# A change to a kernel

A Trainium2 kernel in raw Bass. Each change is traced through the code before it is run; then its result is given, and at the end why.

## The inputs

The reference program's inputs, by name, type and shape:

~~~text
x: float32 [16, 112, 256]
ctx_768: float32 [16, 375, 192]
L0_xattn_Wq1: float32 [256, 1024]
L0_xattn_Wk1: float32 [256, 1024]
L0_xattn_Wv1: float32 [256, 1024]
L0_xattn_Wo1: float32 [1024, 256]
L0_xattn_bo1: float32 [256]
L0_xattn_Wq2: float32 [256, 1024]
L0_xattn_Wk2: float32 [192, 1024]
L0_xattn_Wv2: float32 [192, 1024]
L0_xattn_Wo2: float32 [1024, 256]
L0_xattn_bo2: float32 [256]
L0_xattn_Wp: float32 [256, 2048]
L0_xattn_bp: float32 [2048]
L0_xattn_Wf: float32 [1024, 256]
L0_xattn_bf: float32 [256]
L0_xattn_g1: float32 [256]
L0_xattn_b1: float32 [256]
L0_xattn_g2: float32 [256]
L0_xattn_b2: float32 [256]
L0_xattn_g3: float32 [256]
L0_xattn_b3: float32 [256]
L1_xattn_Wq: float32 [256, 256]
L1_xattn_bq: float32 [256]
L1_xattn_Wk: float32 [192, 256]
L1_xattn_bk: float32 [256]
L1_xattn_Wv: float32 [192, 256]
L1_xattn_bv: float32 [256]
L1_xattn_Wo: float32 [256, 256]
L1_xattn_bo: float32 [256]
L1_xattn_ln_g: float32 [256]
L1_xattn_ln_b: float32 [256]
L1_xattn_W1: float32 [256, 1024]
L1_xattn_b1: float32 [1024]
L1_xattn_W2: float32 [1024, 256]
L1_xattn_b2: float32 [256]
~~~

## The kernel

This version passes the check below. Parts that the changes do not touch are left out, as marked.

~~~python
from contextlib import ExitStack
import concourse.bass as bass
from concourse import mybir
F32 = mybir.dt.float32
F32R = mybir.dt.float32r
ALU = mybir.AluOpType
ACT = mybir.ActivationFunctionType
AX = mybir.AxisListType
B, N, D = 16, 112, 256
S, C = 375, 192
H = 16
NP = H // 2
DH = 64
INNER = H * DH
DL = D // H
FF = 4 * D
KT = D // 128
ST = 126
NS = 3
SP = NS * ST
CR = C - 128
GB = 4
NG = B // GB
GT = GB * N
EPS = 1e-5
LAG = 3
PS = 4
def f32(ap):
    return ap.bitcast(F32)
# ... lines 30 to 32 left out
    sb = lambda name, shape, dt=F32: ctx.enter_context(nc.sbuf_tensor(name, shape, dt))
    k.x = sb("x_tokens", [N, 1 + B + GB, D])
    k.ident = sb("ident", [128, 128])
    k.stage = sb("w_stage", [128, 3, 2048])
    k.ctx_raw = sb("ctx", [ST, NS, C])
    k.vrows = sb("vector_rows", [NCOL, 128])
    k.consts = sb("vector_columns", [128, NCOL])
    k.bcast = sb("bias_rows", [N, 3, D])
    k.half = sb("minus_half", [N, GB])
    k.eps = sb("eps", [N, GB])
    k.ones = sb("ones", [128, 1])
    k.psum = ctx.enter_context(nc.psum_tensor("banks", [128, 8, 512], F32))
    k.bank = [k.psum[:, i, :] for i in range(8)]
    k.sem = lambda name: ctx.enter_context(nc.semaphore(name))
# ... lines 47 to 79 left out
    def __init__(self, nc, sb, sem, p, src, gain, shift, norm=True):
# ... lines 81 to 85 left out
        self.xh = sb(p + "ln_out", [N, GB, D])
        self.yf = sb(p + "xT", [128, KT, GT])
        self.hi = sb(p + "xT_hi", [128, KT, GT], F32R)
        self.lo = sb(p + "xT_lo", [128, KT, GT], F32R)
# ... lines 90 to 94 left out
        self.norm_done = sem(p + "ln_norm_done")
        self.turned = sem(p + "ln_turned")
        self.full_done = sem(p + "ln_full_done")
        self.hi_done = sem(p + "ln_hi_done")
        self.lo_done = sem(p + "ln_lo_done")
# ... lines 100 to 128 left out
    def pe_turn(self, nc, pe, k, g, banks):
        for b in range(GB):
            pe.wait_ge(self.norm_done, g * GB + b + 1)
            for t in range(KT):
                nc.tensor.transpose(banks[t][:, b * N:(b + 1) * N], self.xh[:, b, t * 128:(t + 1) * 128],
                                    k.ident[0:N, 0:N]).then_inc(self.turned, 1)
# ... lines 135 to 163 left out
def mm3(nc, out, wh, wl, xh, xl, kt, last=True):
    for t in range(kt):
        nc.tensor.matmul(out, wh(t), xh(t), start=(t == 0), stop=False)
        nc.tensor.matmul(out, wh(t), xl(t), start=False, stop=False)
        ins = nc.tensor.matmul(out, wl(t), xh(t), start=False, stop=(t == kt - 1))
    return ins
def self_attention(nc, k, a, nxt):
    with ExitStack() as ctx:
        sb = lambda name, shape, dt=F32: ctx.enter_context(nc.sbuf_tensor("A_" + name, shape, dt))
        sem = phase_semaphores(k, 0)
        wh = [sb(f"w{w}_hi", [128, KT, INNER], F32R) for w in "qkv"]
        wl = [sb(f"w{w}_lo", [128, KT, INNER], F32R) for w in "qkv"]
        wo = sb("wo", [128, NP, D])
        gb_rows = sb("gain_shift_rows", [2 * KT, 128])
        first_gb = sb("gain_shift", [128, 2 * KT])
        ln = LN(nc, sb, sem, "", k.x, first_gb[:, 0:KT], first_gb[:, KT:2 * KT])
# ... lines 180 to 184 left out
        oT = sb("oT", [128, NP, N])
        nm = sb("neg_max", [N, 2, 2, 4])
        sm = sb("sums", [N, 2, 2, 4])
        rc = sb("rsums", [N, 2, 2, 4])
        tmp = sb("attn_out", [N, D])
        SB, TB = k.psum[:, 0:4, :], k.bank[4:6]
        OB, YB = k.bank[6], k.bank[7]
        wo_in, w_hi, w_lo, wv_lo = sem("wo_in"), sem("w_hi"), sem("w_lo"), sem("wv_lo")
        gb_in, gb_turned, gb_set = sem("gain_shift_in"), sem("gain_shift_turned"), sem("gain_shift_set")
        init = sem("init")
        qk_mm, q_out, k_out = sem("qk_mm"), sem("q_out"), sem("k_out")
        v_mm, v_act, v_dve = sem("v_mm"), sem("v_act"), sem("v_dve")
        s_done, max_done, exp_done = sem("scores_done"), sem("max_done"), sem("exp_done")
        rcp_done, norm_done, t_done = sem("rcp_done"), sem("norm_done"), sem("turned")
        pt_act, pt_dve, av_done, o_out = sem("probsT_act"), sem("probsT_dve"), sem("av_done"), sem("oT_out")
        y_done, y_out, x_done = sem("y_done"), sem("y_out"), sem("x_done")
        STEPS = 2 * GB
        EXP0, PT0, O0, Y0, X0 = 16, 1, 1, 1, 1
# ... lines 203 to 263 left out
            def queries(g, u):
                act.wait_ge(qk_mm, g * 2 * NP + 2 * u + 1)
                nc.scalar.activation(q[:, u, :], SB[:, 0, 0:GT], ACT.Copy, scale=DH ** -0.5).then_inc(q_out, 1)
# ... lines 267 to 272 left out
            def pt_evac(i):
                act.wait_ge(t_done, 2 * i + 1)
                nc.scalar.activation(PT[:, 0, :, :].rearrange("p u n -> p (u n)"), TB[0][0:N, 0:4 * N], ACT.Copy
                                     ).then_inc(pt_act, 1)
# ... lines 277 to 331 left out
            def keys(g, u):
                dve.wait_ge(qk_mm, g * 2 * NP + 2 * u + 2)
                nc.vector.tensor_copy(kk[:, u, :], SB[:, 1, 0:GT]).then_inc(k_out, 1)
# ... lines 335 to 346 left out
            def pt_evac(i):
                dve.wait_ge(t_done, 2 * i + 2)
                nc.vector.tensor_copy(PT[:, 1, :, :].rearrange("p u n -> p (u n)"), TB[1][0:N, 0:4 * N]
                                      ).then_inc(pt_dve, 1)
# ... lines 351 to 357 left out
            def x_update(t):
                dve.wait_ge(y_out, Y0 + t + 1)
                xt = k.x[:, bass.ds(t, 1), :].rearrange("p a d -> p (a d)")
                nc.vector.tensor_tensor(xt, xt, tmp[:, :], ALU.add).then_inc(x_done, 1)
# ... lines 362 to 428 left out
            def turn(i, par):
                pe.wait_ge(pt_act, i + PT0)
                pe.wait_ge(pt_dve, i + PT0)
                for j in range(2):
                    pe.wait_ge(norm_done, 2 * i + j + 1)
                    for u in range(4):
                        ins = nc.tensor.transpose(TB[j][0:N, u * N:(u + 1) * N], P[:, par, j, u, :], k.ident[0:N, 0:N])
                    ins.then_inc(t_done, 1)
# ... lines 437 to 464 left out
            def new_values(g, n):
                b, c = n // 2, slice(512 * (n % 2), 512 * (n % 2 + 1))
                tok = slice(b * N, (b + 1) * N)
                mm3(nc, (OB, YB)[n % 2][0:N, :], lambda t: ln.hi[:, t, tok], lambda t: ln.lo[:, t, tok],
                    lambda t: wh[2][:, t, c], lambda t: wl[2][:, t, c], KT).then_inc(v_mm, 1)
# ... lines 470 to 529 left out
def mm5(nc, out, lh, rh, turned):
    (w, wl), (c0, c0l, c1) = (rh, lh) if turned else (lh, rh)
    passes = [(w[0], c0), (w[0], c0l), (wl[0], c0), (w[1], c1), (wl[1], c1)]
    for i, (x, y) in enumerate(passes):
        ins = nc.tensor.matmul(out, y if turned else x, x if turned else y, start=(i == 0), stop=(i == 4))
    return ins
# ... lines 536 to 542 left out
        self.T = sb("ctxT", [128, 3, SP], F32R)
        self.loaded = sem("ctx_loaded")
        self.turned = sem("ctx_turned")
        self.hi_done = sem("ctx_hi_done")
        self.lo_done = sem("ctx_lo_done")
# ... lines 548 to 579 left out
def cross_attention(nc, k, a, nxt):
    with ExitStack() as ctx:
        sb = lambda name, shape, dt=F32: ctx.enter_context(nc.sbuf_tensor("B_" + name, shape, dt))
        sem = phase_semaphores(k, 1)
        wqh, wkh, wvh = [sb(f"w{w}_hi", [128, 2, INNER], F32R) for w in "qkv"]
        wql, wkl, wvl = [sb(f"w{w}_lo", [128, 2, INNER], F32R) for w in "qkv"]
        wo = sb("wo", [128, NP, D])
        ln = LN(nc, sb, sem, "", k.x, k.consts[:, 5:7], k.consts[:, 7:9])
# ... lines 588 to 596 left out
        oT = sb("oT", [128, NP, N])
        nm = sb("neg_max", [N, PS, 2])
        sm = sb("sums", [N, PS, 2])
        rc = sb("rsums", [N, PS, 2])
        tmp = sb("attn_out", [N, D])
        SB, TB, OB, YB, PJ = k.bank[0:2], k.bank[2:4], k.bank[4], k.bank[5], k.bank[6:8]
        wo_in, w_hi, w_lo, wv_lo, init = sem("wo_in"), sem("w_hi"), sem("w_lo"), sem("wv_lo"), sem("init")
        q_mm, q_act, q_dve, qh_done, ql_done = sem("q_mm"), sem("q_act"), sem("q_dve"), sem("qh"), sem("ql")
        k_mm, k_hi, k_lo = sem("k_mm"), sem("k_hi_done"), sem("k_lo_done")
        v_mm, v_out = sem("v_mm"), sem("v_out")
        s_done, max_done, exp_done = sem("scores_done"), sem("max_done"), sem("exp_done")
        rcp_done, norm_done, t_done = sem("rcp_done"), sem("norm_done"), sem("turned")
        pt_act, pt_dve, av_done, o_out = sem("probsT_act"), sem("probsT_dve"), sem("av_done"), sem("oT_out")
        y_half, y_done, y_out, x_done = sem("y_half_done"), sem("y_done"), sem("y_out"), sem("x_done")
        EXP0, NORM0, T0, PT0, AV0, O0, Y0 = 2, NP - 1, PS + NP - LAG, 1 + NP - LAG, 2 + NP - LAG - 1, 1 + 1, 1
# ... lines 612 to 652 left out
        def _(act):
# ... lines 654 to 670 left out
            def pt_evac(t, u):
                act.wait_ge(t_done, PS + (t + 1) * NP + u + 1)
                act.wait_ge(av_done, (t + 1) * NP + u + 1)
                nc.scalar.activation(PT[:, u % 2, 0, :, :].rearrange("p s n -> p (s n)"), TB[0][0:ST, 0:NS * N],
                                     ACT.Copy).then_inc(pt_act, 1)
# ... lines 676 to 680 left out
            def keys(t, u, bank):
                act.wait_ge(k_mm, t * NP + u + 1)
                nc.scalar.activation(kh[:, u, :], bank[:, 0:SP], ACT.Copy).then_inc(k_hi, 1)
# ... lines 684 to 716 left out
        def _(dve):
# ... lines 718 to 753 left out
            def pt_evac(t, u):
                dve.wait_ge(t_done, PS + (t + 1) * NP + u + 1)
                dve.wait_ge(av_done, (t + 1) * NP + u + 1)
                nc.vector.tensor_copy(PT[:, u % 2, 1, :, :].rearrange("p s n -> p (s n)"), TB[1][0:ST, 0:NS * N]
                                      ).then_inc(pt_dve, 1)
            def keys(t, u, bank):
                dve.wait_ge(k_hi, t * NP + u + 1)
                nc.vector.tensor_tensor(kl[:, u, :], bank[:, 0:SP], f32(kh[:, u, :]), ALU.subtract).then_inc(k_lo, 1)
            def x_update(t):
                dve.wait_ge(y_done, t + 2)
                dve.wait_ge(x_done, t + 1)
                nc.vector.tensor_tensor(tmp[:, :], YB[0:N, 0:D], k.bcast[:, 1, :], ALU.add).then_inc(y_out, 1)
                dve.wait_ge(y_out, Y0 + t + 2)
                xt = k.x[:, bass.ds(t + 1, 1), :].rearrange("p a d -> p (a d)")
                nc.vector.tensor_tensor(xt, xt, tmp[:, :], ALU.add).then_inc(x_done, 1)
# ... lines 769 to 799 left out
        def _(pe):
# ... lines 801 to 807 left out
            def keys(t, u, bank):
                m = slice(128 * u, 128 * (u + 1))
                mm5(nc, bank[:, 0:SP], ([wkh[:, i, m] for i in range(2)], [wkl[:, i, m] for i in range(2)]),
                    cx.cols(slice(0, SP)), False).then_inc(k_mm, 1)
            def new_values(t, u):
                h, s = u // NS, u % NS
                n = slice(512 * h, 512 * (h + 1))
                mm5(nc, PJ[1][0:ST, :], cx.cols(slice(ST * s, ST * (s + 1))),
                    ([wvh[:, i, n] for i in range(2)], [wvl[:, i, n] for i in range(2)]), True).then_inc(v_mm, 1)
            def scores(t, u):
# ... lines 818 to 827 left out
            def turn(t, u):
# ... lines 829 to 836 left out
            def values(t, u):
# ... lines 838 to 852 left out
            def project(t, part):
# ... lines 854 to 912 left out
def feed_forward(nc, k, a, nxt, p, gated, load_out, wp_raw, wf_raw, wp_name, wf_name, cols, src, gain, shift):
    with ExitStack() as ctx:
        sb = lambda name, shape, dt=F32: ctx.enter_context(nc.sbuf_tensor(p + name, shape, dt))
        sem = phase_semaphores(k, 0)
# ... lines 917 to 921 left out
        ln = LN(nc, sb, sem, "", src, gain, shift)
        hi, lo = [[b, sb("xT_odd" + n, [128, KT, GT], F32R)] for b, n in ((ln.hi, "_hi"), (ln.lo, "_lo"))]
# ... lines 924 to 928 left out
        AB, GBK, YB, TB = k.bank[0:2], k.bank[2:4], k.bank[4:6], k.bank[6:8]
# ... lines 930 to 932 left out
        yT_done, y_turned, x_done = sem("yT_done"), sem("y_turned"), sem("x_done")
# ... lines 934 to 1004 left out
        def _(dve):
# ... lines 1006 to 1031 left out
            with dve.Fori(0, NG // 2) as pair:
                for odd in range(2):
# ... lines 1034 to 1054 left out
                    for i in range(GB // 2):
                        dve.wait_ge(y_turned, g * GB + 2 * i + 2)
                        xt = k.x[:, bass.ds(g * GB + 2 * i + 1, 2), :].rearrange("p a d -> p (a d)")
# ... lines 1058 to 1108 left out
def narrow_attention(nc, k, a, nxt):
    with ExitStack() as ctx:
        sb = lambda name, shape, dt=F32: ctx.enter_context(nc.sbuf_tensor("D_" + name, shape, dt))
        sem = phase_semaphores(k, 1)
        MT, SLOTS = H // 4, 2 * D
        wqh, wql = [sb(f"wq_{n}", [128, 2, SLOTS], F32R) for n in ("hi", "lo")]
        wkh, wkl = [sb(f"wk_{n}", [128, 2, D], F32R) for n in ("hi", "lo")]
        wvh, wvl = [sb(f"wv_{n}", [128, 2, D], F32R) for n in ("hi", "lo")]
        wo = sb("wo", [128, MT, D])
        ln = LN(nc, sb, sem, "", k.x, None, None, norm=False)
        bq, bk = k.consts[:, 45:49], k.consts[:, 49:51]
        ctx_full = sb("ctx_full", [128, 2, SP])
        ctxT = sb("ctxT", [128, 2, 3, SP], F32R)
        qg = sb("q_group", [128, MT, GT])
        qh = sb("q_hi", [128, MT, N], F32R)
        ql = sb("q_lo", [128, MT, N], F32R)
        kf = sb("k_full", [128, SP])
        kh = sb("k_hi", [128, 2, SP], F32R)
        kl = sb("k_lo", [128, 2, SP], F32R)
        v = sb("v", [ST, 2, NS, H, 2, DL])
# ... lines 1129 to 1134 stand in the diff
        sm = sb("sums", [N, 2, H])
        rc = sb("rsums", [N, H])
        rce = sb("rsums_wide", [N, H, 32])
        bqs = sb("bq_scaled", [128, MT])
        SB, TB = k.psum[:, 0:4, :], k.psum[:, 4:6, :]
        OB, PJ = k.bank[6], k.bank[7]
# ... lines 1141 to 1157 stand in the diff
        def _(sp):
            sp.dma_start(bv[:, :, :].rearrange("p h d -> p (h d)"),
                         a["L1_xattn_bv"].rearrange("(o n) -> o n", o=1).to_broadcast([ST, D])).then_inc(bv_in, 16)
            wos = a["L1_xattn_Wo"].rearrange("(c j s d) n -> j d c s n", c=2, j=4, s=2)
            for j in range(4):
                for r in range(2):
                    for c in range(2):
                        at = 32 * j + DL * r
                        sp.dma_start(wo[at:at + DL, 2 * c:2 * c + 2, :], wos[j, :, c, :, :]).then_inc(wo_in, 16)
# ... lines 1167 to 1178 stand in the diff
            for w in (wqh, wql):
                nc.gpsimd.memset(f32(w[:, :, :].rearrange("p t n -> p (t n)")), 0.0).then_inc(wq_zero, 1)
            nc.gpsimd.memset(k.y[:, 1 + B:1 + B + GB, :], 0.0).then_inc(k.ypad_set, 1)
            nc.gpsimd.memset(P[:, :, :, :], 0.0).then_inc(init, 1)
            nc.gpsimd.memset(PT[:, :, :], 0.0).then_inc(init, 1)
            nc.gpsimd.memset(v[:, 1, :, :, 0, :].rearrange("p s h d -> p (s h) d"), 0.0).then_inc(init, 1)
# ... lines 1185 to 1188 left out
            def queries_split(g, t, b, m):
                nc.gpsimd.tensor_tensor(qh[:, m, :], qg[:, m, b * N:(b + 1) * N],
                                        k.ones[:, :].to_broadcast([128, N]), ALU.mult).then_inc(qh_done, 1)
                pool.wait_ge(qh_done, t * MT + m + 1)
                nc.gpsimd.tensor_tensor(ql[:, m, :], qg[:, m, b * N:(b + 1) * N], f32(qh[:, m, :]),
                                        ALU.subtract).then_inc(ql_done, 1)
            def keys_split(n, c):
                pool.wait_ge(k_out, n + 1)
                nc.gpsimd.tensor_tensor(kh[:, c, :], kf[:, :], k.ones[:, :].to_broadcast([128, SP]), ALU.mult
                                        ).then_inc(k_hi, 1)
# ... lines 1199 to 1223 stand in the diff
                    for m in range(MT):
                        if m == 1:
# ... lines 1226 to 1251 stand in the diff
            act.wait_ge(wq_zero, 2)
            for t in range(2):
                to = wqh[:, t, :].rearrange("p (c s j r d) -> p c s j r d", c=2, s=2, j=4, r=2)
                raw = raws["q"][:, t, :].rearrange("p (c j s d) -> p c j s d", c=2, j=4, s=2)
                for s in range(2):
                    nc.scalar.activation(to[:, :, s, :, s, :], raw[:, :, :, s, :], ACT.Copy).then_inc(w_hi, 1)
            act.wait_ge(k.w_in["L1_xattn_Wv"], CONTEXT_LOADS)
            nc.scalar.activation(wvh[:, :, :], raws["v"], ACT.Copy).then_inc(w_hi, 1)
# ... lines 1260 to 1266 stand in the diff
            def exps(i, t, odd, m, half):
                act.wait_ge(max_done, 2 * i + half + 1)
                for j in range(2 * half, 2 * half + 2):
                    nc.scalar.activation(P[:, m % 2, j, 0:S], SB[0:N, j, 0:S], ACT.Exp, bias=nm[:, m % 2, j:j + 1],
                                         accum_out=sm[:, odd, 4 * m + j:4 * m + j + 1]).then_inc(exp_done, 1)
            def keys(n, c):
                act.wait_ge(k_mm, n + 1)
# ... lines 1274 to 1284 stand in the diff
                                     ).then_inc(q_act, 1)
            act.wait_ge(k_mm, 1)
            nc.scalar.activation(kf[:, :], PJ[:, 0:SP], ACT.Identity, bias=bk[:, 0:1]).then_inc(k_out, 1)
# ... lines 1288 to 1337 stand in the diff
                to = wql[:, t, :].rearrange("p (c s j r d) -> p c s j r d", c=2, s=2, j=4, r=2)
                hi = f32(wqh[:, t, :]).rearrange("p (c s j r d) -> p c s j r d", c=2, s=2, j=4, r=2)
                raw = raws["q"][:, t, :].rearrange("p (c j s d) -> p c j s d", c=2, j=4, s=2)
                for s in range(2):
                    nc.vector.tensor_tensor(to[:, :, s, :, s, :], raw[:, :, :, s, :], hi[:, :, s, :, s, :], ALU.subtract
                                            ).then_inc(w_lo, 1)
# ... lines 1344 to 1355 stand in the diff
                dve.wait_ge(t_done, 2 * i + 2)
                nc.vector.tensor_copy(PT[:, 2:4, :], TB[0:ST, :, 0:NS * N]).then_inc(pt_dve, 1)
            def two_values(n, odd, bank):
                dve.wait_ge(v_mm, n)
                nc.vector.tensor_copy(v[:, odd, 0:2, :, 0, :], bank[0:ST, 0:2 * D].rearrange("p (s h d) -> p s h d", s=2, d=DL)
                                      ).then_inc(v_out, 1)
            def last_values(n, odd, bank):
                dve.wait_ge(v_mm, n)
                nc.vector.tensor_copy(v[:, odd, 2, :, 0, :], bank[0:ST, 0:D].rearrange("p (h d) -> p h d", d=DL)
                                      ).then_inc(v_out, 1)
            def rsums(t, odd):
                dve.wait_ge(exp_done, EXP0 + 16 * t)
# ... lines 1368 to 1457 stand in the diff
                          ([wvh[:, i, :] for i in range(2)], [wvl[:, i, :] for i in range(2)]), True)
                if s:
                    ins.then_inc(v_mm, 1)
            def queries(m, bank):
                n = slice(128 * m, 128 * (m + 1))
                mm3(nc, bank[:, 0:GT], lambda t: wqh[:, t, n], lambda t: wql[:, t, n],
                    lambda t: ln.hi[:, t, :], lambda t: ln.lo[:, t, :], KT).then_inc(q_mm, 1)
            def scores(t, m):
# ... lines 1466 to 1468 left out
                for p, (x, y) in enumerate(((qh, kh), (qh, kl), (ql, kh))):
                    for j in range(4):
                        r = slice(32 * j, 32 * j + 32)
                        ins = nc.tensor.matmul(SB[0:N, j, 0:SP], x[r, m, :], y[r, m // 2, :], start=(p == 0),
                                               stop=(p == 2), tile_position=(32 * j, 0))
                ins.then_inc(s_done, 1)
            def turn(m, half):
                for j in range(2):
                    for s in range(NS):
# ... lines 1478 to 1483 stand in the diff
                        h = 8 * (m // 2) + 2 * j + m % 2
                        ins = nc.tensor.matmul(OB[32 * j:32 * j + 32, m * N:(m + 1) * N],
                                               v[:, odd, s, h, :, :].rearrange("p r d -> p (r d)"),
# ... lines 1487 to 1608 stand in the diff
        resident(nc, ctx, k)
        k.shared = ({}, {})
        k.c_in, k.rows_in, k.out_done = k.sem("vectors_in"), k.sem("rows_in"), k.sem("out_done")
        k.x_in, k.w_in = [k.sem(f"x_in{i}") for i in range(2)], {w: k.sem(f"{w}_in") for w in WEIGHTS}
        k.half_set, k.ident_set, k.pad_set = k.sem("half_set"), k.sem("ident_set"), k.sem("pad_set")
# ... lines 1614 to 1674 left out
~~~

## The check

Each version is built for the chip and then run in the instruction-level simulator with its race detector on. The run must end, and the outputs must be finite and agree with the reference within bounds. A version can fail by a data race, a semaphore race, a deadlock, NaN or inf, wrong values, a read of memory that it has not written, or a refusal by the build. The simulator fills memory that was never written with NaN and refuses most reads of bytes that still belong to an earlier tile.

## Change 1, to the kernel above

~~~diff
--- before.py
+++ after.py
@@ -1129,6 +1129,7 @@
         bv = sb("bv_rows", [ST, H, DL])
         P = sb("probs", [N, 2, 4, SP])
         PT = sb("probsT", [ST, 4, NS * N])
+        o_raw = sb("o_raw", [128, MT * N])
         oT = sb("oT", [128, MT * N])
         rbs = sb("rsums_turned", [128, MT * N])
         nm = sb("neg_max", [N, 2, 4])
@@ -1141,17 +1142,19 @@
         wo_in, w_hi, w_lo, init, wq_zero = sem("wo_in"), sem("w_hi"), sem("w_lo"), sem("init"), sem("wq_zeroed")
         q_mm, q_act, q_dve, qh_done, ql_done = sem("q_mm"), sem("q_act"), sem("q_dve"), sem("qh"), sem("ql")
         c_loaded, c_turned = sem("ctx_loaded"), sem("ctx_turned")
-        c_act, c_dve = sem("ctx_out_act"), sem("ctx_out_dve")
+        c_out, l_out = sem("ctx_out"), sem("ln_pairs_out")
         c_hi, c_lo = sem("ctx_hi_done"), sem("ctx_lo_done")
         k_mm, k_out, k_hi, k_lo = sem("k_mm"), sem("k_out"), sem("k_hi_done"), sem("k_lo_done")
         v_mm, v_out, bv_in, bv_set = sem("v_mm"), sem("v_out"), sem("bv_in"), sem("bv_set")
         s_done, max_done, exp_done = sem("scores_done"), sem("max_done"), sem("exp_done")
         t_done, pt_act, pt_dve = sem("turned"), sem("probsT_act"), sem("probsT_dve")
-        rcp_done, rce_done, rb_mm, rb_out = sem("rcp_done"), sem("rcp_wide"), sem("rsums_mm"), sem("rsums_out")
+        rcp_done, rce_done, rb_mm = sem("rcp_done"), sem("rcp_wide"), sem("rsums_mm")
+        rb_act, rb_dve, raw_out = sem("rsums_out_act"), sem("rsums_out_dve"), sem("o_raw_out")
         av_done, o_out = sem("av_done"), sem("oT_out")
         y_done, y_out = sem("y_done"), sem("y_out")
         x_done, bqs_set = sem("x_done"), sem("bq_scaled")
-        S0, EXP0, PT0, Y0 = 4, 4, 1, 1
+        EXP0, Y0 = 4, 1
+        SPARE = NS * N
         CTX_LOADS = Context.LOADS
         block = ctx.enter_context(nc.Block(no_gpsimd_drain=True))
         @block.sync
@@ -1167,12 +1170,12 @@
             nxt(sp)
             clear_semaphores(sp, k, 0)
             with sp.Fori(1, B) as t:
-                sp.wait_ge(c_turned, t)
+                sp.wait_ge(c_turned, NS * t)
                 load_context(sp, k.ctx_raw, a["ctx_768"], t, c_loaded)
             for n in range(2):
-                sp.wait_ge(c_turned, B + n)
+                sp.wait_ge(c_turned, NS * (B + n))
                 load_context(sp, k.ctx_raw, a["ctx_768"], 0, c_loaded)
-            sp.wait_ge(c_turned, B + 2)
+            sp.wait_ge(c_turned, NS * (B + 2))
             sp.wait_ge(ln.lo_done, (NG + 1) * KT)
         @block.gpsimd
         def _(pool):
@@ -1199,25 +1202,33 @@
                 pool.wait_ge(k_hi, n + 1)
                 nc.gpsimd.tensor_tensor(kl[:, c, :], kf[:, :], f32(kh[:, c, :]), ALU.subtract).then_inc(k_lo, 1)
             def context_split(t, odd):
-                pool.wait_ge(c_act, t)
-                pool.wait_ge(c_dve, t)
+                pool.wait_ge(c_out, NS * t)
                 nc.gpsimd.tensor_tensor(ctxT[:, odd, 0, :], ctx_full[:, 0, :], k.ones[:, :].to_broadcast([128, SP]),
                                         ALU.mult).then_inc(c_hi, 1)
-                nc.gpsimd.tensor_tensor(ctxT[0:CR, odd, 2, :], ctx_full[0:CR, 1, :],
-                                        k.ones[0:CR, :].to_broadcast([CR, SP]), ALU.mult).then_inc(c_hi, 1)
+                nc.gpsimd.tensor_tensor(ctxT[:, odd, 2, :], ctx_full[:, 1, :], k.ones[:, :].to_broadcast([128, SP]),
+                                        ALU.mult).then_inc(c_hi, 1)
                 pool.wait_ge(c_hi, 2 * t + 1)
                 nc.gpsimd.tensor_tensor(ctxT[:, odd, 1, :], ctx_full[:, 0, :], f32(ctxT[:, odd, 0, :]), ALU.subtract
                                         ).then_inc(c_lo, 1)
                 pool.wait_ge(c_hi, 2 * t + 2)
                 pool.wait_ge(c_lo, 2 * t + 1)
-                nc.gpsimd.tensor_tensor(ctxT[CR:128, odd, 2, :], ctx_full[0:CR, 1, :], f32(ctxT[0:CR, odd, 2, :]),
+                nc.gpsimd.tensor_tensor(ctxT[0:CR, odd, 2, :], ctx_full[CR:128, 1, :], f32(ctxT[CR:128, odd, 2, :]),
                                         ALU.subtract).then_inc(c_lo, 1)
                 pool.wait_ge(c_lo, 2 * t + 2)
+            def o_scaled(t):
+                pool.wait_ge(raw_out, t + 1)
+                pool.wait_ge(rb_dve, t + 1)
+                pool.wait_ge(rb_act, t + 1)
+                nc.gpsimd.tensor_tensor(oT[:, :], o_raw[:, :], rbs[:, :], ALU.mult).then_inc(o_out, 1)
+            def x_update(t):
+                pool.wait_ge(y_out, Y0 + t + 1)
+                xt = k.x[:, bass.ds(t, 1), :].rearrange("p a d -> p (a d)")
+                yt = k.y[:, bass.ds(t, 1), :].rearrange("p a d -> p (a d)")
+                nc.gpsimd.tensor_tensor(xt, xt, yt, ALU.add).then_inc(x_done, 1)
             keys_split(0, 0)
             for m in range(MT):
                 pool.wait_ge((q_act, q_dve)[m % 2], m // 2 + 1)
                 queries_split(0, 0, 0, m)
-            context_split(1, 1)
             with pool.Fori(0, NG) as g:
                 for b in range(GB):
                     t = g * GB + b
@@ -1226,26 +1237,32 @@
                             keys_split(2 * t + 1, 1)
                         if m == 3:
                             keys_split(2 * t + 2, 0)
-                        pool.wait_ge(s_done, S0 + 4 * t + m + 1)
+                        pool.wait_ge(s_done, 4 * t + m + 1)
                         if b == 3:
-                            pool.wait_ge((q_act, q_dve, q_dve, q_act)[m], 2 * g + 3 + (m >= 2))
+                            pool.wait_ge((q_dve, q_act)[m % 2], 2 * g + 3 + m // 2)
                         queries_split(g, t + 1, (b + 1) % GB, m)
+                        if m == 0:
+                            context_split(t + 1, 1 - b % 2)
+                        if m == 1:
+                            o_scaled(t)
                         if m == 3:
-                            context_split(t + 2, b % 2)
+                            x_update(t)
                         if b == 2 and m < KT:
-                            pool.wait_ge(ln.full_done, (g + 1) * KT + m + 1)
+                            pool.wait_ge(l_out, GB * (g + 1))
                             nc.gpsimd.tensor_tensor(ln.hi[:, m, :], ln.yf[:, m, :], k.ones[:, :].to_broadcast([128, GT]),
                                                     ALU.mult).then_inc(ln.hi_done, 1)
                         if b == 2 and m >= KT:
                             pool.wait_ge(ln.hi_done, (g + 1) * KT + m - KT + 1)
                             nc.gpsimd.tensor_tensor(ln.lo[:, m - KT, :], ln.yf[:, m - KT, :], f32(ln.hi[:, m - KT, :]),
                                                     ALU.subtract).then_inc(ln.lo_done, 1)
+            o_scaled(B)
+            x_update(B)
         @block.scalar
         def _(act):
             raws = {w: k.stage[:, 2, 512 * i:512 * (i + 1)].rearrange("p (t n) -> p t n", t=2) for i, w in enumerate("qkv")}
-            act.wait_ge(c_turned, 1)
+            act.wait_ge(c_turned, NS)
             nc.scalar.activation(ctxT[:, 0, 0, :], PJ[:, 0:SP], ACT.Copy).then_inc(c_hi, 1)
-            nc.scalar.activation(ctxT[0:CR, 0, 2, :], OB[0:CR, 0:SP], ACT.Copy).then_inc(c_hi, 1)
+            nc.scalar.activation(ctxT[CR:128, 0, 2, :], OB[CR:128, 0:SP], ACT.Copy).then_inc(c_hi, 1)
             act.wait_ge(k.w_in["L1_xattn_Wk"], CONTEXT_LOADS)
             nc.scalar.activation(wkh[:, :, :], raws["k"], ACT.Copy).then_inc(w_hi, 1)
             act.wait_ge(k.w_in["L1_xattn_Wq"], 16)
@@ -1260,7 +1277,6 @@
             ln.act_full(nc, act, 0, (TB[:, 0, :], TB[:, 1, :]))
             ln.act_round(nc, act, 0)
             act.sem_inc(exp_done, EXP0)
-            act.sem_inc(pt_act, PT0)
             def pt_evac(i):
                 act.wait_ge(t_done, 2 * i + 1)
                 nc.scalar.activation(PT[:, 0:2, :], TB[0:ST, :, 0:NS * N], ACT.Copy).then_inc(pt_act, 1)
@@ -1274,11 +1290,17 @@
                 act.wait_ge(k_lo, n)
                 nc.scalar.activation(kf[:, :], PJ[:, 0:SP], ACT.Identity, bias=bk[:, c:c + 1]).then_inc(k_out, 1)
             def rsums(t):
-                act.wait_ge(rb_mm, t + 1)
-                nc.scalar.activation(rbs[:, :], TB[:, 0, 0:MT * N], ACT.Copy).then_inc(rb_out, 1)
-            def context_out(t, bank):
-                act.wait_ge(c_turned, t + 1)
-                nc.scalar.activation(ctx_full[:, 0, :], bank[:, 0:SP], ACT.Copy).then_inc(c_act, 1)
+                act.wait_ge(rb_mm, 2 * t + 2)
+                nc.scalar.activation(rbs[:, 2 * N:4 * N].rearrange("p (j n) -> p j n", j=2), TB[:, :, SPARE:SPARE + N],
+                                     ACT.Copy).then_inc(rb_act, 1)
+            def raw_values(t):
+                act.wait_ge(av_done, 4 * t + 1)
+                nc.scalar.activation(o_raw[:, :], OB[:, 0:MT * N], ACT.Copy).then_inc(raw_out, 1)
+            def context_out(t, s):
+                act.wait_ge(c_turned, NS * t + s + 1)
+                act.wait_ge(c_lo, 2 * t)
+                nc.scalar.activation(ctx_full[:, :, ST * s:ST * (s + 1)], TB[:, :, SPARE:SPARE + ST], ACT.Copy
+                                     ).then_inc(c_out, 1)
             def queries(n, m, bank):
                 act.wait_ge(q_mm, n)
                 nc.scalar.activation(qg[:, m, :], bank[:, 0:GT], ACT.Identity, bias=bqs[:, m:m + 1], scale=DL ** -0.5
@@ -1288,50 +1310,50 @@
             act.wait_ge(bqs_set, 1)
             queries(1, 0, SB[:, 0, :])
             queries(3, 2, SB[:, 2, :])
-            context_out(1, PJ)
+            act.wait_ge(c_turned, NS + 2)
+            nc.scalar.activation(ctx_full[:, :, 0:2 * ST], TB[:, :, 0:2 * ST], ACT.Copy).then_inc(c_out, 2)
             with act.Fori(0, NG) as g:
                 for b in range(GB):
                     t = g * GB + b
                     for m in range(MT):
                         i = 4 * t + m
-                        if b == 1 and m == 0:
-                            ln.act_full(nc, act, g + 1, (TB[:, 0, :], TB[:, 1, :]))
-                        if b == 3 and m == 0:
-                            act.wait_ge(ql_done, 4 * t + 1)
-                            queries(g * MT + 5, 0, TB[:, 0, :])
+                        pt_evac(i)
+                        if m == 0:
+                            context_out(t + 1, 2)
                         if m == 1:
                             rsums(t)
-                        if b == 3 and m == 2:
-                            act.wait_ge(ql_done, 4 * t + 4)
-                            queries(g * MT + 8, 3, TB[:, 1, :])
-                        if m == 3:
-                            context_out(t + 2, TB[:, 0, :])
-                        pt_evac(i)
+                            raw_values(t)
+                        if m >= 2:
+                            context_out(t + 2, m - 2)
                         exps(i, t, b % 2, m, 0)
+                        if m % 2 == 0 and b == 3:
+                            keys(2 * t + 1 + m // 2, 1 - m // 2)
                         exps(i, t, b % 2, m, 1)
-                        if m == 0:
-                            keys(2 * t + 1, 1)
-                        if m == 2:
-                            keys(2 * t + 2, 0)
+                        if m % 2 == 0 and b != 3:
+                            keys(2 * t + 1 + m // 2, 1 - m // 2)
+                        if m % 2 and b == 3:
+                            act.wait_ge(ql_done, 4 * t + m + 1)
+                            queries(g * MT + MT + m + 1, m, PJ)
             pt_evac(4 * B)
+            context_out(B + 1, 2)
             rsums(B)
+            raw_values(B)
         @block.vector
         def _(dve):
-            dve.sem_inc(pt_dve, PT0)
             dve.sem_inc(y_out, Y0)
             nc.vector.tensor_scalar(bqs[:, :], bq, DL ** -0.5, None, ALU.mult).then_inc(bqs_set, 1)
             for b in range(GB):
                 ln.dve_norm(nc, dve, 0, b, True)
             dve.wait_ge(c_hi, 2)
             nc.vector.tensor_tensor(ctxT[:, 0, 1, :], PJ[:, 0:SP], f32(ctxT[:, 0, 0, :]), ALU.subtract).then_inc(c_lo, 1)
-            nc.vector.tensor_tensor(ctxT[CR:128, 0, 2, :], OB[0:CR, 0:SP], f32(ctxT[0:CR, 0, 2, :]), ALU.subtract
+            nc.vector.tensor_tensor(ctxT[0:CR, 0, 2, :], OB[CR:128, 0:SP], f32(ctxT[CR:128, 0, 2, :]), ALU.subtract
                                     ).then_inc(c_lo, 1)
             for w in (wkl, wvl):
-                nc.vector.memset(f32(w[CR:128, 1, :]), 0.0).then_inc(init, 1)
+                nc.vector.memset(f32(w[0:CR, 1, :]), 0.0).then_inc(init, 1)
             raws = {w: k.stage[:, 2, 512 * i:512 * (i + 1)].rearrange("p (t n) -> p t n", t=2) for i, w in enumerate("qkv")}
             dve.wait_ge(w_hi, 1)
             nc.vector.tensor_tensor(wkl[:, 0, :], raws["k"][:, 0, :], f32(wkh[:, 0, :]), ALU.subtract)
-            nc.vector.tensor_tensor(wkl[0:CR, 1, :], raws["k"][0:CR, 1, :], f32(wkh[0:CR, 1, :]), ALU.subtract
+            nc.vector.tensor_tensor(wkl[CR:128, 1, :], raws["k"][CR:128, 1, :], f32(wkh[CR:128, 1, :]), ALU.subtract
                                     ).then_inc(w_lo, 1)
             dve.wait_ge(w_hi, 5)
             for t in range(2):
@@ -1344,12 +1366,12 @@
             ln.dve_rest(nc, dve, 0)
             dve.wait_ge(w_hi, 6)
             nc.vector.tensor_tensor(wvl[:, 0, :], raws["v"][:, 0, :], f32(wvh[:, 0, :]), ALU.subtract)
-            nc.vector.tensor_tensor(wvl[0:CR, 1, :], raws["v"][0:CR, 1, :], f32(wvh[0:CR, 1, :]), ALU.subtract
+            nc.vector.tensor_tensor(wvl[CR:128, 1, :], raws["v"][CR:128, 1, :], f32(wvh[CR:128, 1, :]), ALU.subtract
                                     ).then_inc(w_lo, 1)
             nc.vector.memset(sm[:, 1, :], 1.0).then_inc(init, 1)
             def maxima(i, m, half):
                 if half == 0:
-                    dve.wait_ge(s_done, S0 + i + 1)
+                    dve.wait_ge(s_done, i + 1)
                 nc.vector.tensor_reduce(nm[:, m % 2, 2 * half:2 * half + 2], SB[0:N, 2 * half:2 * half + 2, 0:S], AX.X,
                                         ALU.max, negate=True).then_inc(max_done, 1)
             def pt_evac(i):
@@ -1368,90 +1390,71 @@
                 nc.vector.reciprocal(rc[:, :], sm[:, odd, :]).then_inc(rcp_done, 1)
                 dve.wait_ge(rcp_done, t + 1)
                 nc.vector.tensor_copy(rce[:, :, :], rc[:, :].unsqueeze(2).to_broadcast([N, H, 32])).then_inc(rce_done, 1)
-            def o_scaled(t):
-                dve.wait_ge(rb_out, t + 1)
-                dve.wait_ge(av_done, 4 * t + 2)
-                nc.vector.tensor_tensor(oT[:, :], OB[:, 0:MT * N], rbs[:, :], ALU.mult).then_inc(o_out, 1)
-            def context_out(t, bank):
-                dve.wait_ge(c_turned, t + 1)
-                nc.vector.tensor_copy(ctx_full[0:CR, 1, :], bank[0:CR, 0:SP]).then_inc(c_dve, 1)
+            def rsums_out(t):
+                dve.wait_ge(rb_mm, 2 * t + 1)
+                nc.vector.tensor_copy(rbs[:, 0:2 * N].rearrange("p (j n) -> p j n", j=2), TB[:, :, SPARE:SPARE + N]
+                                      ).then_inc(rb_dve, 1)
+            def tokens_turned(g, b):
+                dve.wait_ge(ln.turned, (g * GB + b + 1) * KT)
+                dve.wait_ge(ln.lo_done, g * KT)
+                nc.vector.tensor_copy(ln.yf[:, :, b * N:(b + 1) * N], TB[:, :, SPARE:SPARE + N]).then_inc(l_out, 1)
             def y_update(t):
                 dve.wait_ge(y_done, t + 1)
                 yt = k.y[:, bass.ds(t, 1), :].rearrange("p a d -> p (a d)")
-                nc.vector.tensor_tensor(yt, PJ[0:N, 0:D], k.bcast[:, 2, :], ALU.add).then_inc(y_out, 1)
-            def x_update(t):
-                dve.wait_ge(y_out, Y0 + t + 1)
-                xt = k.x[:, bass.ds(t, 1), :].rearrange("p a d -> p (a d)")
-                yt = k.y[:, bass.ds(t, 1), :].rearrange("p a d -> p (a d)")
-                nc.vector.tensor_tensor(xt, xt, yt, ALU.add).then_inc(x_done, 1)
+                nc.vector.tensor_tensor(yt, PJ[0:N, D:2 * D], k.bcast[:, 2, :], ALU.add).then_inc(y_out, 1)
             def queries(n, m, bank):
                 dve.wait_ge(q_mm, n)
                 nc.vector.tensor_scalar(qg[:, m, :], bank[:, 0:GT], bq[:, m:m + 1], DL ** -0.5, ALU.add, ALU.mult
                                         ).then_inc(q_dve, 1)
             two_values(1, 0, OB)
-            last_values(2, 0, TB[:, 0, :])
+            last_values(2, 0, PJ)
             queries(2, 1, SB[:, 1, :])
             queries(4, 3, SB[:, 3, :])
-            context_out(1, TB[:, 1, :])
-            dve.wait_ge(v_out, 2)
+            dve.wait_ge(v_out, 1)
             nc.vector.memset(OB[:, 0:MT * N], 0.0).then_inc(init, 1)
             with dve.Fori(0, NG) as g:
                 for b in range(GB):
                     t = g * GB + b
                     for m in range(MT):
                         i = 4 * t + m
-                        if m == 0 and b != 3:
+                        if m == 0:
                             rsums(t, 1 - b % 2)
-                        if m == 0 and b == 3:
-                            dve.wait_ge(ql_done, 4 * t + 2)
-                            queries(g * MT + 6, 1, TB[:, 1, :])
-                        if m == 1 and b == 3:
-                            dve.wait_ge(ql_done, 4 * t + 3)
-                            queries(g * MT + 7, 2, TB[:, 1, :])
-                        if m == 1:
-                            o_scaled(t)
-                        if m == 2:
-                            last_values(2 * (t + 2), 1 - b % 2, TB[:, 0, :])
-                        if m == 3:
-                            context_out(t + 2, TB[:, 1, :])
                         maxima(i, m, 0)
                         maxima(i, m, 1)
                         pt_evac(i)
-                        if m == 0 and b == 3:
-                            rsums(t, 1 - b % 2)
+                        if m == 0:
+                            rsums_out(t)
+                        if b == 0 and m == 3:
+                            tokens_turned(g + 1, 0)
+                        if b == 1 and m >= 1:
+                            tokens_turned(g + 1, m)
                         if m == 1:
                             two_values(2 * (t + 1) + 1, 1 - b % 2, PJ)
                         if m == 3:
+                            last_values(2 * (t + 2), 1 - b % 2, PJ)
                             y_update(t)
-                            x_update(t)
                         if b == 0:
                             ln.dve_norm(nc, dve, g + 1, m)
+                        if m % 2 == 0 and b == 3:
+                            dve.wait_ge(ql_done, 4 * t + m + 1)
+                            queries(g * MT + MT + m + 1, m, PJ)
             rsums(B, 1)
             pt_evac(4 * B)
-            o_scaled(B)
+            rsums_out(B)
             y_update(B)
-            x_update(B)
         @block.tensor
         def _(pe):
-            def context_turn(banks):
-                for s in range(NS):
-                    cols = slice(ST * s, ST * (s + 1))
-                    nc.tensor.transpose(banks[0][:, cols], k.ctx_raw[:, s, 0:128], k.ident[0:ST, 0:ST])
-                    ins = nc.tensor.transpose(banks[1][0:CR, cols], k.ctx_raw[:, s, 128:C], k.ident[0:ST, 0:ST])
-                ins.then_inc(c_turned, 1)
+            def context_turn(s, a_out, b_out):
+                nc.tensor.transpose(a_out, k.ctx_raw[:, s, 0:128], k.ident[0:ST, 0:ST])
+                nc.tensor.transpose(b_out, k.ctx_raw[:, s, C - 128:C], k.ident[0:ST, 0:ST]).then_inc(c_turned, 1)
             pe.wait_ge(k.first_ctx_in[1], CTX_LOADS)
-            context_turn((PJ, OB))
+            for s in range(NS):
+                context_turn(s, PJ[:, ST * s:ST * (s + 1)], OB[:, ST * s:ST * (s + 1)])
             ln.pe_turn(nc, pe, k, 0, (TB[:, 0, :], TB[:, 1, :]))
-            pe.sem_inc(s_done, S0)
-            def keys(odd, c, lo, hi):
+            def keys(odd, c):
                 n = slice(128 * c, 128 * (c + 1))
-                hs, ls, mix = [ctxT[:, odd, i, :] for i in range(3)]
-                passes = [(wkh[:, 0, n], hs), (wkh[:, 0, n], ls), (wkl[:, 0, n], hs), (wkh[:, 1, n], mix),
-                          (wkl[:, 1, n], mix)]
-                for p in range(lo, hi):
-                    ins = nc.tensor.matmul(PJ[:, 0:SP], passes[p][0], passes[p][1], start=(p == 0), stop=(p == 4))
-                if hi == 5:
-                    ins.then_inc(k_mm, 1)
+                mm5(nc, PJ[:, 0:SP], ([wkh[:, i, n] for i in range(2)], [wkl[:, i, n] for i in range(2)]),
+                    [ctxT[:, odd, i, :] for i in range(3)], False).then_inc(k_mm, 1)
             def new_values(odd, s, out):
                 n = slice(ST * s, ST * (s + 1))
                 ins = mm5(nc, out, [ctxT[:, odd, i, n] for i in range(3)],
@@ -1478,6 +1481,17 @@
                         ins = nc.tensor.transpose(TB[0:ST, j, s * N:(s + 1) * N],
                                                   P[:, m % 2, 2 * half + j, ST * s:ST * (s + 1)], k.ident[0:N, 0:N])
                 ins.then_inc(t_done, 1)
+            def rsums(half):
+                for j in range(2):
+                    m = 2 * half + j
+                    ins = nc.tensor.transpose(TB[:, j, SPARE:SPARE + N],
+                                              rce[:, 4 * m:4 * m + 4, :].rearrange("p j r -> p (j r)"), k.ident[0:N, 0:N])
+                ins.then_inc(rb_mm, 1)
+            def tokens_turn(g, b):
+                pe.wait_ge(ln.norm_done, g * GB + b + 1)
+                for j in range(KT):
+                    nc.tensor.transpose(TB[:, j, SPARE:SPARE + N], ln.xh[:, b, j * 128:(j + 1) * 128], k.ident[0:N, 0:N]
+                                        ).then_inc(ln.turned, 1)
             def values(odd, m):
                 for s in range(NS):
                     for j in range(4):
@@ -1487,122 +1501,120 @@
                                                PT[:, j, s * N:(s + 1) * N], start=(s == 0), stop=(s == NS - 1),
                                                tile_position=(0, 32 * j))
                 ins.then_inc(av_done, 1)
-            def rsums():
+            def project():
                 for m in range(MT):
-                    ins = nc.tensor.transpose(TB[:, 0, m * N:(m + 1) * N],
-                                              rce[:, 4 * m:4 * m + 4, :].rearrange("p j r -> p (j r)"), k.ident[0:N, 0:N])
-                ins.then_inc(rb_mm, 1)
-            def project(lo, hi):
-                for m in range(lo, hi):
-                    ins = nc.tensor.matmul(PJ[0:N, 0:D], oT[:, m * N:(m + 1) * N], wo[:, m, :], start=(m == 0),
+                    ins = nc.tensor.matmul(PJ[0:N, D:2 * D], oT[:, m * N:(m + 1) * N], wo[:, m, :], start=(m == 0),
                                            stop=(m == MT - 1))
-                if hi == MT:
-                    ins.then_inc(y_done, 1)
+                ins.then_inc(y_done, 1)
             pe.wait_ge(w_lo, 1)
             pe.wait_ge(c_lo, 2)
-            keys(0, 0, 0, 5)
+            keys(0, 0)
             pe.wait_ge(ln.lo_done, KT)
             pe.wait_ge(w_lo, 6)
             new_values(0, 0, OB[0:ST, 0:D])
             new_values(0, 1, OB[0:ST, D:2 * D])
-            new_values(0, 2, TB[0:ST, 0, 0:D])
             for m in range(MT):
                 queries(m, SB[:, m, :])
             pe.wait_ge(k_out, 1)
+            new_values(0, 2, PJ[0:ST, 0:D])
             pe.wait_ge(c_loaded, CTX_LOADS)
-            context_turn((PJ, TB[:, 1, :]))
+            for s in range(NS - 1):
+                context_turn(s, TB[:, 0, ST * s:ST * (s + 1)], TB[:, 1, ST * s:ST * (s + 1)])
             pe.wait_ge(init, 7)
+            pe.wait_ge(c_out, 2)
+            context_turn(NS - 1, TB[:, 0, SPARE:SPARE + ST], TB[:, 1, SPARE:SPARE + ST])
+            turn(3, 0)
             pe.wait_ge(bv_set, 2 * NS)
             pe.wait_ge(wo_in, 16 * 16)
             pe.wait_ge(q_act, 2)
             pe.wait_ge(q_dve, 2)
             pe.wait_ge(v_out, 2)
-            pe.wait_ge(c_act, 1)
-            pe.wait_ge(c_dve, 1)
             with pe.Fori(0, NG) as g:
                 for b in range(GB):
                     t, odd = g * GB + b, b % 2
                     for m in range(MT):
                         i = 4 * t + m
-                        pe.wait_ge(pt_act, i + PT0)
-                        pe.wait_ge(pt_dve, i + PT0)
-                        if m == 2:
-                            pe.wait_ge(o_out, t + 1)
-                            pe.wait_ge(v_out, 2 * (t + 1))
-                        values(odd if m >= 2 else 1 - odd, (m - 2) % 4)
-                        if b == 1 and m == 0:
-                            ln.pe_turn(nc, pe, k, g + 1, (TB[:, 0, :], TB[:, 1, :]))
-                        if b == 3 and m == 0:
-                            pe.wait_ge(ln.lo_done, (g + 2) * KT)
-                            queries(0, TB[:, 0, :])
-                            queries(1, TB[:, 1, :])
-                        if m == 1:
+                        scores(t, m)
+                        pe.wait_ge(pt_act, i + 1)
+                        if m == 0:
+                            pe.wait_ge(c_out, NS * (t + 1))
                             pe.wait_ge(rce_done, t + 1)
-                            rsums()
-                        if b == 3 and m == 1:
-                            queries(2, TB[:, 1, :])
-                        if m == 2:
-                            new_values(1 - odd, 2, TB[0:ST, 0, 0:D])
-                        if b == 3 and m == 2:
-                            queries(3, TB[:, 1, :])
-                        if m == 3:
-                            pe.wait_ge(c_loaded, (t + 2) * CTX_LOADS)
-                            context_turn((TB[:, 0, :], TB[:, 1, :]))
-                        scores(t, m)
-                        if b == 1 and m == 0:
-                            pe.wait_ge(ln.full_done, (g + 2) * KT)
-                        if b == 3 and m == 0:
-                            pe.wait_ge(q_act, 2 * g + 3)
-                            pe.wait_ge(q_dve, 2 * g + 3)
-                        if m == 1:
-                            pe.wait_ge(rb_out, t + 1)
-                        if b == 3 and m == 1:
-                            pe.wait_ge(q_dve, 2 * g + 4)
-                        if m == 2:
-                            pe.wait_ge(v_out, 2 * (t + 2))
-                        if b == 3 and m == 2:
-                            pe.wait_ge(q_act, 2 * g + 4)
-                        if m == 3:
-                            pe.wait_ge(c_act, t + 2)
-                            pe.wait_ge(c_dve, t + 2)
-                        turn((m - 1) % 4, 0)
+                            turn(3, 1)
+                            rsums(0)
+                        else:
+                            if m == 1:
+                                pe.wait_ge(rb_act, t + 1)
+                            else:
+                                pe.wait_ge(c_out, NS * (t + 1) + m - 1)
+                            turn(m - 1, 1)
+                            if b == 0 and m == 3:
+                                tokens_turn(g + 1, 0)
+                            if b == 1:
+                                tokens_turn(g + 1, m)
                         if m == 0:
                             pe.wait_ge(y_out, t + Y0)
-                            keys(odd, 1, 0, 3)
+                            pe.wait_ge(q_act, 2 * g + 2)
+                            keys(odd, 1)
                         if m == 1:
                             pe.wait_ge(k_out, 2 * t + 2)
                             pe.wait_ge(c_lo, 2 * (t + 2))
+                            if b == 3:
+                                pe.wait_ge(q_dve, 2 * g + 3)
                             new_values(1 - odd, 0, PJ[0:ST, 0:D])
+                            new_values(1 - odd, 1, PJ[0:ST, D:2 * D])
                         if m == 2:
-                            keys(1 - odd, 0, 0, 3)
+                            pe.wait_ge(v_out, 2 * (t + 1) + 1)
+                            if b == 3:
+                                pe.wait_ge(q_act, 2 * g + 3)
+                            keys(1 - odd, 0)
                         if m == 3:
                             pe.wait_ge(k_out, 2 * t + 3)
-                            project(0, 2)
-                        pe.wait_ge(pt_act, i + PT0 + 1)
-                        turn((m - 1) % 4, 1)
+                            if b == 3:
+                                pe.wait_ge(q_dve, 2 * g + 4)
+                            new_values(1 - odd, 2, PJ[0:ST, 0:D])
+                            pe.wait_ge(o_out, t + 1)
+                            project()
+                        pe.wait_ge(pt_dve, i + 1)
+                        if m == 1:
+                            pe.wait_ge(raw_out, t + 1)
+                            pe.wait_ge(v_out, 2 * (t + 1))
+                        values(1 - odd if m == 0 else odd, (m - 1) % 4)
+                        if b == 3:
+                            if m == 0:
+                                pe.wait_ge(ln.lo_done, (g + 2) * KT)
+                            if m % 2 == 0:
+                                pe.wait_ge(k_out, 2 * t + 2 + m // 2)
+                            if m == 1:
+                                pe.wait_ge(v_out, 2 * (t + 1) + 1)
+                            if m == 3:
+                                pe.wait_ge(y_out, t + 1 + Y0)
+                            queries(m, PJ)
+                        pe.wait_ge(exp_done, 16 * t + 4 * m + 2 + EXP0)
                         if m == 0:
-                            keys(odd, 1, 3, 5)
-                        if m == 1:
-                            new_values(1 - odd, 1, PJ[0:ST, D:2 * D])
-                        if m == 2:
-                            keys(1 - odd, 0, 3, 5)
-                        if m == 3:
-                            project(2, 4)
-            pe.wait_ge(pt_act, 4 * B + PT0)
-            pe.wait_ge(pt_dve, 4 * B + PT0)
-            values(1, 2)
+                            pe.wait_ge(rb_dve, t + 1)
+                            turn(0, 0)
+                            rsums(1)
+                        else:
+                            if b == 0 and m == 3:
+                                pe.wait_ge(l_out, GB * g + 1)
+                            if b == 1:
+                                pe.wait_ge(l_out, GB * g + m + 1)
+                            pe.wait_ge(c_loaded, (t + 2) * CTX_LOADS)
+                            turn(m, 0)
+                            context_turn(m - 1, TB[:, 0, SPARE:SPARE + ST], TB[:, 1, SPARE:SPARE + ST])
+            pe.wait_ge(pt_act, 4 * B + 1)
+            pe.wait_ge(c_out, NS * (B + 1))
             pe.wait_ge(exp_done, 16 * B + EXP0)
-            turn(3, 0)
-            pe.wait_ge(pt_act, 4 * B + PT0 + 1)
+            pe.wait_ge(rce_done, B + 1)
             turn(3, 1)
-            pe.wait_ge(pt_act, 4 * B + PT0 + 1)
-            pe.wait_ge(pt_dve, 4 * B + PT0 + 1)
-            pe.wait_ge(rce_done, B + 1)
-            rsums()
+            rsums(0)
+            pe.wait_ge(pt_dve, 4 * B + 1)
             values(1, 3)
+            pe.wait_ge(rb_dve, B + 1)
+            rsums(1)
             pe.wait_ge(o_out, B + 1)
             pe.wait_ge(y_out, B + Y0)
-            project(0, 4)
+            project()
 def program(nc, a, out):
     with ExitStack() as ctx:
         k = Core()
~~~

### Trace

1. Hunks in order.
 - SBUF gains `o_raw` [128, MT*N], 1792 bytes per partition.
 - Semaphores: `c_out`, `l_out`, `rb_act`, `rb_dve`, `raw_out` replace `c_act`, `c_dve`, `rb_out`. `S0` and `PT0` go. `SPARE = 336`.
 - SP waits on `c_turned` scale by NS.
 - Pool: new `context_split` (hi rows now 64:128), plus `o_scaled` and `x_update`.
 - ACT: `raw_values`, context pieces, `rsums` half 1, odd `queries` from PJ.
 - DVE: `rsums_out`, `tokens_turned`, even `queries`, y from PJ[D:2D].
 - PE: turns, context pieces, rsums and tokens share banks 4 and 5 (TB). Keys, values, queries and project share bank 7 (PJ).

2. Does the swapped context half stay consistent? The turned slice is `C - 128:C`, columns 64:192, so channels 128:192 land on partitions 64:128. ACT and DVE then write hi rows 64:128 and lo rows 0:64. `wkl` and `wvl` are zeroed on 0:64 and filled on 64:128, which matches. `wkh` copies all of `raws`. The stage load is left out, but the old form already needed both halves to carry the same 64 rows. In the Pool split the whole mix row is written first, then rows 0:64 are overwritten after `c_hi` 2t+2. Both inputs start at partition 64, so start quadrants match.

3. Context counts. `c_turned` is 3, then 5 and 6 in the prologue. ACT adds 2 to `c_out` after 5, and `context_out(1, 2)` waits for 6 and makes 3. `context_split(1)` waits for 3. At t=0 PE turns pieces 0, 1, 2 after m=1, 2, 3 (7, 8, 9). ACT waits for 7 at m=2, 8 at m=3, 9 at the next m=0. At t=15 the total is 54, and SP's last wait is 3*18 = 54. The epilogue's `c_out` wait is 51: 2 + 3*16 + 1 = 51. `c_lo` 2t before `context_out(t, s)` means split t-1 is done, so `ctx_full` is free. These counts agree.

4. Turn counts. The prologue `turn(3, 0)` gives `t_done` 1; ACT `pt_evac(0)` waits for 1. `turn(3, 1)` gives 2; DVE waits for 2. After 64 steps the count is 129, ACT's epilogue wait is 129, and DVE's 130 follows `turn(3, 1)`. Is PT overwritten while read? `t_done` 2i+1 comes after the previous `values` on PE, whose matmuls complete in program order, so the writer is ordered.

5. `o_raw`, `rbs`, `oT`. `av_done` 4t+1 comes from `values(1 - odd, 3)` at m=0, and `raw_values(t)` waits for it. Is `o_scaled(t-1)` finished reading `o_raw` by then? PE waited for `o_out` t before `project` in iteration t-1, ahead of that `values`; closed. `rb_mm` 2t+1 and 2t+2 feed DVE columns 0:2N and ACT columns 2N:4N, and Pool waits for both. The epilogue needs 33 and 34, `raw_out` 17 and `o_out` 17; all are reached.

6. Queries. The prologue leaves `q_act` and `q_dve` at 2. In group 0, b=3: DVE takes m=0, 2 (3, 4), ACT takes m=1, 3 (3, 4). Pool waits `(q_dve, q_act)[m % 2]`, `2*g + 3 + m//2`: 3, 3, 4, 4. PE waits for `q_dve` 3, `q_act` 3, `q_dve` 4, and `q_act` 2g+2 at the next m=0. Writes of `qg[:, m, :]` wait for `ql_done` 4t+m+1, the last split of the old group.

7. Tokens. Group 0 leaves `ln.turned` at 8. `tokens_turned(1, 0)` waits for 10, then 12, 14, 16 at b=1. `l_out` reaches 4 before Pool's hi pass at b=2. `ln.lo_done` g*KT protects `yf`.

8. Starts and ends. `init` counts 3 Pool, 2 weight memsets, `sm` and OB: 7. `s_done` without S0 is 1 after the first scores, which is what Pool and `maxima(0)` wait for. `v_out` 2(t+1)+1 after `two_values` matches. No cycle appears: PE waits only for the first exps half before `turn(m, 0)`, and ACT's b=3 `keys` follow keys already issued. The lines at the head of `scores` are left out.

9. Operand checks. TB columns reach 336+126 = 462 of 512, and PJ[D:2D] ends at 512. Pool touches SBUF only. `then_inc(c_out, 2)` on an ACT instruction is unusual; the Trainium skill says compute semaphores go by 1 without describing a refusal, so it stays a small risk. The full space sum cannot be formed.

10. Bank ownership of TB. At m=1..3 PE runs `turn(m, 0)`, whose last transpose increments `t_done` to 2(i+1)+1, then `context_turn(m - 1, TB[:, 0, SPARE:...], TB[:, 1, SPARE:...])`. ACT's `pt_evac(i+1)` waits only for that `t_done` and reads `TB[0:ST, :, 0:NS * N]`. What keeps this read apart from the context transposes? The columns are disjoint (0:336 against 336:462), but both banks and the quadrants are the same. ACT waits for `c_turned` only later, in `context_out`. PE waits for `c_loaded` before the turn, and for nothing between the turn and the context write. For t=0, m=1: `t_done` 5 releases ACT `pt_evac(2)` while PE may be writing piece 0.

11. Can program order rescue it? PE order lies entirely before and after the increment; the increment is on the earlier instruction, so the later transposes are unordered with ACT. The Trainium skill's PSUM page says a TensorE write with a ScalarE or VectorE read of one bank and quadrant collides even at disjoint columns, and that the guard must go by bank. The suspicion stands.

12. The same shape recurs. `turn(3, 1)` increments `t_done` to 2, then `rsums(0)` writes banks 4 and 5 while DVE `pt_evac(0)` may read them. `tokens_turn` follows `turn(m - 1, 1)` likewise. In PJ, `new_values(1 - odd, 2, PJ[0:ST, 0:D])` increments `v_mm`, then `project()` writes PJ[D:2D] after only `o_out`, while DVE `last_values` may read PJ. The removed code held `rb_out`, `c_act` and `c_dve` around every TB use, and no second writer followed a released turn.

13. Earliest instance: t=0, m=0, `turn(3, 1)` then `rsums(0)` against DVE `pt_evac(0)`, once DVE has passed its maxima; `t_done` is its only other condition. Numerically the columns never mix, so values would come out right if only bytes were compared. Byte-level counts, starts and ends all close. The forecast is a bank conflict between PE writes and the evacuating engine; the residual chance of a pass is that the detector orders by bytes rather than by bank.

Verdict before the run: it fails with a data race (chance of passing: 45 in 100).

### Result

The version failed with a data race.

~~~text
PsumBankConflict: PSUM bank conflict (core 0): DVE READ(banks) and the earlier PE WRITE(banks) both use PSUM bank 4, partitions 0-31, and nothing orders them: the earlier instruction is PE instruction #6241 and engine DVE is only synchronized with PE instructions through #6240.
Prior Instruction I-6105 :  PE Matmult out=[dt.float32@banks_set+2384:[[4096, 128], [1, 112]]] in=[dt.float32@ident_set:[[128, 112], [1, 112]], dt.float32@D_rsums_wide_set:[[512, 112], [1, 128]]] start_tensor_calc=True stop_tensor_calc=True is_transpose=True tile_size=(128, 128) tile_position=(0, 0) 
Current Instruction I-5598 : DVE TensorCopy wait:S[odd_turned]>=R[DVE_tmp_5595] out=[dt.float32@D_probsT_set+672:[[1344, 126], [1, 672]]] in=[dt.float32@banks_set+2048:[[4096, 126], [512, 2], [1, 336]]]  update:S[odd_probsT_dve]++1
~~~

## Trying a fix

Steps 12 and 13 found it: PE #6241 is the first `rsums(0)` transpose, bank 4 at byte 2384, and #6240 the last transpose of `turn(3, 1)`, which releases DVE's `pt_evac`. Writing shared columns before the releasing instruction cures every TB instance and the PJ pair.

~~~diff
--- before.py
+++ after.py
@@ -1540,6 +1540,6 @@
                             pe.wait_ge(c_out, NS * (t + 1))
                             pe.wait_ge(rce_done, t + 1)
+                            rsums(0)
                             turn(3, 1)
-                            rsums(0)
                         else:
                             if m == 1:
@@ -1547,9 +1547,9 @@
                             else:
                                 pe.wait_ge(c_out, NS * (t + 1) + m - 1)
-                            turn(m - 1, 1)
                             if b == 0 and m == 3:
                                 tokens_turn(g + 1, 0)
                             if b == 1:
                                 tokens_turn(g + 1, m)
+                            turn(m - 1, 1)
                         if m == 0:
                             pe.wait_ge(y_out, t + Y0)
@@ -1572,7 +1572,7 @@
                             if b == 3:
                                 pe.wait_ge(q_dve, 2 * g + 4)
-                            new_values(1 - odd, 2, PJ[0:ST, 0:D])
                             pe.wait_ge(o_out, t + 1)
                             project()
+                            new_values(1 - odd, 2, PJ[0:ST, 0:D])
                         pe.wait_ge(pt_dve, i + 1)
                         if m == 1:
@@ -1593,6 +1593,6 @@
                         if m == 0:
                             pe.wait_ge(rb_dve, t + 1)
+                            rsums(1)
                             turn(0, 0)
-                            rsums(1)
                         else:
                             if b == 0 and m == 3:
@@ -1601,12 +1601,12 @@
                                 pe.wait_ge(l_out, GB * g + m + 1)
                             pe.wait_ge(c_loaded, (t + 2) * CTX_LOADS)
+                            context_turn(m - 1, TB[:, 0, SPARE:SPARE + ST], TB[:, 1, SPARE:SPARE + ST])
                             turn(m, 0)
-                            context_turn(m - 1, TB[:, 0, SPARE:SPARE + ST], TB[:, 1, SPARE:SPARE + ST])
             pe.wait_ge(pt_act, 4 * B + 1)
             pe.wait_ge(c_out, NS * (B + 1))
             pe.wait_ge(exp_done, 16 * B + EXP0)
             pe.wait_ge(rce_done, B + 1)
+            rsums(0)
             turn(3, 1)
-            rsums(0)
             pe.wait_ge(pt_dve, 4 * B + 1)
             values(1, 3)
~~~

Each reader takes `pt_evac` before the spare columns, and `last_values` before `y_update`, so the wait on the last PE write covers both column ranges. No count changes, and every wait still stands before the writes it guards. `project` now precedes `new_values`, but its `o_out` comes from Pool's m == 1 work, so no cycle appears. What weighs against a pass is a fault hidden behind the first, likely in left-out waits of `scores` or in the swapped context rows. Chance of passing: 80 in 100.

The patched version passed the check.

The run confirms that no bank conflict is left in the simulator; the patched version was not run on a chip. The patch cures the fault by reordering. The increments of the turns now come after the extra transposes, so evacuation can no longer overlap them, and `new_values(1 - odd, 2, ...)` waits for `o_out`. For bank 7, a wait for `v_out` at `2 * (t + 2)` before `project()` would also serve. The bank 7 hunk was not tested alone. The 2384 that the fix calls a byte is an offset in float32 elements: bank 4 starts at element 2048, and `SPARE` adds 336.

## Why change 1 failed

The deciding rule is the one that the message states and the Trainium skill's PSUM page gives: two engines are kept apart by bank and quadrant of 32 partitions, whatever the columns.

In the loop before the change, `rsums()` preceded the turn with a `rb_out` wait between them, and after a turn had released its reader no TB write followed until the waits on `pt_act` or `pt_dve`.

A chip would be harmed where the accesses overlap: the skill page gives `PSUM_COLLISION` and wrong read data even at disjoint columns (not run).

The trace in hindsight. Steps 10 to 13 decided it: an increment on the turn, then further writes to the same banks, with step 13 naming the reported pair. Recounted and correct: 54 for `c_turned`, 51 for `c_out`, 129 and 130 for `t_done`, 33 and 34 for `rb_mm`, 7 for `init`.

Step 12 is false in "held `rb_out`, `c_act` and `c_dve` around every TB use": other TB uses were held by `ln.full_done`, `v_out`, `q_act` and `q_dve`.

The result settles step 13's doubt: the detector goes by bank, not by bytes. The build also accepted `then_inc(c_out, 2)`. The bank 7 fault of step 12 is real by the code, though not the one reported; the patched version closes it by issuing `project()` before the `new_values` whose `v_mm` releases `last_values`.

To carry over. When a change puts extra PSUM writes into spare columns of a shared bank, check each one against every access, by another engine, to that bank in the same 32-partition quadrants: the two must be ordered, for example with the write before the increment that releases the reader, or after a wait for the reader to finish. Disjoint columns do not separate them.
